# A change to a kernel

A Trainium2 kernel in raw Bass. Each change is traced through the code before it is run; then its result is given, and at the end why.

## The kernel

This version passes the check below.

~~~python
from contextlib import ExitStack
import concourse.bass as bass
from concourse import mybir
F32 = mybir.dt.float32
F32R = mybir.dt.float32r
ALU = mybir.AluOpType
ACT = mybir.ActivationFunctionType
AX_X = mybir.AxisListType.X
P = 128
def gated_xattn_moe(nc, x, ctx, g_xattn, g_ffn, Wq, bq, Wk, bk, Wv, bv, Wo, bo,
                    Wg, bg, W1, b1, W2, b2, out):
    B, NQ, D = x.shape
    _, NK, KD = ctx.shape
    HEADS = 16
    HD = D // HEADS
    SCALE = float(HD) ** -0.5
    LN_EPS, GATE_EPS = 1e-5, 1e-12
    KT = 12
    KP = NK // KT
    HQ = HEADS * NQ
    HALF = HQ // 2
    CR = KD + 2
    GT = 4
    NG = KT // GT
    MT = HQ // P
    MC = 3
    CK = NK // MC
    PAIRS = HEADS // 2
    PQ = 2 * NQ
    VW = 32
    J, R = 4, 2
    TOK = B * NQ
    TT = TOK // P
    NE, HID = W1.shape[0], W1.shape[2]
    SL = HID // P
    CH = TOK // HALF
    TOP = 2
    GATE_STEPS = 19
    SMALL = 15
    assert KT * KP == NK and MT * P == HQ and TT * P == TOK and CH * HALF == TOK
    assert MC * CK == NK and D == P and NQ % TT == 0
    with ExitStack() as stack:
        def sb(name, shape, dt=F32):
            return stack.enter_context(nc.sbuf_tensor(name, shape, dt))
        def psum(name, shape):
            return stack.enter_context(nc.psum_tensor(name, shape, F32))
        def sem(name):
            return stack.enter_context(nc.semaphore(name))
        x1_dram = nc.dram_tensor("x1_scratch", [TOK, D], F32, kind="Internal").ap()
        scores_ps = psum("scores_ps", [P, 2, 2, 512])
        prep_ps = psum("prep_ps", [P, 2, 512])
        pv_ps = psum("pv_ps", [P, 512])
        misc_ps = psum("misc_ps", [P, 512])
        ident = sb("ident", [P, P])
        head_mask = sb("head_mask", [P, HEADS])
        wq = sb("wq", [P, D])
        bq_c = sb("bq_c", [P, 1])
        wk_rows = sb("wk_rows", [CR, D])
        wk_fold = sb("wk_fold", [P, CR])
        wv_rows = sb("wv_rows", [CR, D])
        wv_h = sb("wv_h", [CR, D], F32R)
        wv_l = sb("wv_l", [CR, D], F32R)
        wo = sb("wo", [P, D])
        gate_in = sb("gate_in", [P, 2])
        gate_tanh = sb("gate_tanh", [P, 2])
        bo_b = sb("bo_b", [NQ, D])
        bo_gated = sb("bo_gated", [NQ, D])
        wg = sb("wg", [P, NE])
        wg_h = sb("wg_h", [P, NE], F32R)
        wg_l = sb("wg_l", [P, NE], F32R)
        bg_b = sb("bg_b", [P, NE])
        w1 = [sb(f"w1_{k}", [P, HID]) for k in range(2)]
        w1_h = sb("w1_h", [P, NE, HID], F32R)
        w1_l = sb("w1_l", [P, NE, HID], F32R)
        b1_rows = sb("b1_rows", [NE * SL, P])
        b1_c = sb("b1_c", [P, NE * SL])
        w2 = sb("w2", [P, NE * SL, D])
        b2_r = sb("b2_r", [2 * NE, D])
        b2_h = sb("b2_h", [2 * NE, D], F32R)
        b2_l = sb("b2_l", [2 * NE, D], F32R)
        lower = sb("lower", [P, NE, NE])
        expert_pick = sb("expert_pick", [2 * NE, NE, P], F32R)
        pick_f = sb("pick_f", [2 * NE, NE, P])
        tok = sb("tok", [P, TT, D])
        tok_c = sb("tok_c", [P, TT, D])
        y_sb = tok_c
        gated = tok_c[:].rearrange("p t d -> p (t d)")[:, 0:3 * HALF].rearrange("p (n c) -> p n c", n=3)
        ln_sum = sb("ln_sum", [P, TT])
        ln_mean = sb("ln_mean", [P, TT])
        ln_sq = sb("ln_sq", [P, TT])
        ln_var = sb("ln_var", [P, TT])
        ln_std = sb("ln_std", [P, TT])
        ln_rstd = sb("ln_rstd", [P, TT])
        xnT = sb("xnT", [P, TOK])
        squares = xnT[:].rearrange("p (t d) -> p t d", t=TT)
        qT_all = sb("qT_all", [P, TOK])
        cmp_gt = qT_all[:, 0:HALF * 2].rearrange("p (t n) -> p t n", t=TT)
        cmp_eq = qT_all[:, HALF * 2:].rearrange("p (t n) -> p t n", t=TT)
        gelu = qT_all[:, 0:3 * HALF].rearrange("p (n c) -> p n c", n=3)
        x2_h = sb("x2_h", [P, TOK], F32R)
        x2_l = sb("x2_l", [P, TOK], F32R)
        nat = [sb(f"nat{k}", [KP, KT, CR]) for k in range(2)]
        ctx_h = [sb(f"ctx_h{k}", [CR, KT, KP], F32R) for k in range(2)]
        ctx_l = [sb(f"ctx_l{k}", [CR, KT, KP], F32R) for k in range(2)]
        q_h = [sb(f"q_h{k}", [CR, HQ], F32R) for k in range(2)]
        q_l = [sb(f"q_l{k}", [CR, HQ], F32R) for k in range(2)]
        val = [sb(f"val{k}", [KP, KT, PAIRS, VW]) for k in range(2)]
        prob = [sb(f"prob{k}", [KP, HQ]) for k in range(2)]
        x_res = [sb(f"x_res{k}", [NQ, D]) for k in range(2)]
        x_bo = [sb(f"x_bo{k}", [NQ, D]) for k in range(2)]
        x1 = [sb(f"x1_{k}", [NQ, D]) for k in range(2)]
        q_diag = sb("q_diag", [P, HEADS, NQ])
        part_max = sb("part_max", [P, MT, MC])
        neg_max = sb("neg_max", [P, MT])
        acc = sb("acc", [P, R, 2, NQ])
        den_inv = sb("den_inv", [NQ, HEADS])
        heads = sb("heads", [NQ, D])
        headsT = sb("headsT", [P, NQ])
        logit = sb("logit", [P, TT, NE])
        lmax = sb("lmax", [P, TT])
        lexp = sb("lexp", [P, TT, NE])
        lsum = sb("lsum", [P, TT])
        gates = sb("gates", [P, TT, NE])
        rank = sb("rank", [P, TT, NE])
        gate_hl = sb("gate_hl", [P, TT, 2 * NE], F32R)
        gT2 = sb("gT2", [2 * NE, TOK], F32R)
        small_loaded = sem("small_loaded")
        tok_loaded = sem("tok_loaded")
        w1_loaded = [sem(f"w1_loaded{k}") for k in range(2)]
        w2_loaded = sem("w2_loaded")
        nat_loaded = [sem(f"nat_loaded{k}") for k in range(2)]
        x_res_loaded = [sem(f"x_res_loaded{k}") for k in range(2)]
        x1_stored = [sem(f"x1_stored{k}") for k in range(2)]
        x1_loaded = sem("x1_loaded")
        out_stored = sem("out_stored")
        consts_ready = sem("consts_ready")
        frames_ready = sem("frames_ready")
        ln_step = sem("ln_step")
        ln_act = sem("ln_act")
        xn_transposed = sem("xn_transposed")
        xn_copied = sem("xn_copied")
        q_projected = sem("q_projected")
        q_copied = sem("q_copied")
        wk_transposed = sem("wk_transposed")
        wk_copied = sem("wk_copied")
        weights_split = sem("weights_split")
        tanh_ready = sem("tanh_ready")
        bo_ready = sem("bo_ready")
        ctx_transposed = sem("ctx_transposed")
        ctx_h_ready = sem("ctx_h_ready")
        ctx_l_ready = sem("ctx_l_ready")
        q_diag_ready = sem("q_diag_ready")
        q_folded = sem("q_folded")
        q_h_ready = sem("q_h_ready")
        q_l_ready = sem("q_l_ready")
        max_scored = sem("max_scored")
        max_reduced = sem("max_reduced")
        neg_max_ready = sem("neg_max_ready")
        max_row_done = sem("max_row_done")
        max_row_copied = sem("max_row_copied")
        val_done = sem("val_done")
        val_copied = sem("val_copied")
        scored = sem("scored")
        exp_done = sem("exp_done")
        pv_done = sem("pv_done")
        acc_copied = sem("acc_copied")
        acc_transposed = sem("acc_transposed")
        den_ready = sem("den_ready")
        heads_ready = sem("heads_ready")
        heads_transposed = sem("heads_transposed")
        headsT_copied = sem("headsT_copied")
        projected = sem("projected")
        x_bo_ready = sem("x_bo_ready")
        x1_ready = sem("x1_ready")
        w1_h_ready = sem("w1_h_ready")
        w1_split = sem("w1_split")
        x2_h_ready = sem("x2_h_ready")
        x2_l_ready = sem("x2_l_ready")
        logits_done = sem("logits_done")
        gate_step = sem("gate_step")
        gates_transposed = sem("gates_transposed")
        gates_copied = sem("gates_copied")
        hidden_done = sem("hidden_done")
        gelu_done = sem("gelu_done")
        spread_done = sem("spread_done")
        gated_done = sem("gated_done")
        summed = sem("summed")
        sum_copied = sem("sum_copied")
        y_transposed = sem("y_transposed")
        y_ready = sem("y_ready")
        ctx_v = ctx.rearrange("b (p t) c -> b p t c", t=KT)
        x_tok = x.rearrange("b q d -> (b q) d").rearrange("(p t) d -> p t d", t=TT)
        x1_b = x1_dram.rearrange("(b q) d -> b q d", q=NQ)
        x1_tok = x1_dram.rearrange("(p t) d -> p t d", t=TT)
        out_tok = out.rearrange("b q d -> (b q) d").rearrange("(p t) d -> p t d", t=TT)
        def row(v):
            return v.rearrange("(a n) -> a n", a=1)
        def spread(v, shape):
            return v.to_broadcast(shape)
        def batches(engine, main):
            main(0, 0, True, False)
            with engine.Fori(0, (B - 2) // 2) as i:
                main(2 * i + 1, 1, False, False)
                main(2 * i + 2, 0, False, False)
            main(B - 1, 1, False, True)
        block = stack.enter_context(nc.Block())
        @block.sync
        def _(sp):
            sp.dma_start(tok[:], x_tok).then_inc(tok_loaded, 16)
            for b in range(2):
                sp.dma_start(nat[b][:, :, 1:1 + KD], ctx_v[b]).then_inc(nat_loaded[b], 16)
                sp.dma_start(x_res[b][:], x[b]).then_inc(x_res_loaded[b], 16)
            def load(b, k):
                sp.wait_ge(ctx_transposed, NG * b - NG)
                sp.dma_start(nat[k][:, :, 1:1 + KD], ctx_v[b]).then_inc(nat_loaded[k], 16)
                sp.wait_ge(x_bo_ready, b - 1)
                sp.dma_start(x_res[k][:], x[b]).then_inc(x_res_loaded[k], 16)
            def store(b, k):
                sp.wait_ge(x1_ready, b + 1)
                sp.dma_start(x1_b[b], x1[k][:]).then_inc(x1_stored[k], 16)
            load(2, 0)
            load(3, 1)
            with sp.Fori(0, (B - 4) // 2) as i:
                for k in range(2):
                    load(2 * i + 4 + k, k)
                    store(2 * i + k, k)
            for e in range(NE):
                if e >= 2:
                    sp.wait_ge(w1_split, e - 1)
                sp.dma_start(w1[e % 2][:], W1[e]).then_inc(w1_loaded[e % 2], 16)
            sp.dma_start(w2[:], W2.rearrange("e (s p) d -> p (e s) d", p=P)).then_inc(w2_loaded, 16)
            for b in range(B - 4, B):
                store(b, b % 2)
            for k in range(2):
                sp.wait_ge(x1_stored[k], 16 * (B // 2))
            sp.dma_start(tok[:], x1_tok).then_inc(x1_loaded, 16)
            for n in range(4):
                sp.wait_ge(y_ready, n + 1)
                tiles = slice(4 * n, min(4 * n + 4, TT))
                sp.dma_start(out_tok[:, tiles], y_sb[:, tiles]).then_inc(out_stored, 16)
            sp.wait_ge(out_stored, 64)
        @block.gpsimd
        def _(pool):
            for k in range(2):
                for c in (0, CR - 1):
                    last = nc.gpsimd.memset(nat[k][:, :, c:c + 1], 1.0)
                last.then_inc(frames_ready, 1)
            nc.gpsimd.memset(ident[:], 0.0)
            nc.gpsimd.memset(head_mask[:], 1.0)
            nc.gpsimd.memset(lower[:], 1.0)
            nc.gpsimd.memset(pick_f[:], 0.0).then_inc(frames_ready, 1)
            pool.wait_ge(frames_ready, 3)
            nc.gpsimd.affine_select(out=ident[:], in_=ident[:], compare_op=ALU.not_equal, fill=1.0,
                                    base=0, pattern=[[-1, P]], channel_multiplier=1).then_inc(consts_ready, 1)
            nc.gpsimd.affine_select(out=head_mask[:], in_=head_mask[:], compare_op=ALU.is_ge, fill=0.0,
                                    base=0, pattern=[[-HD, HEADS]], channel_multiplier=1).then_inc(consts_ready, 1)
            pool.wait_ge(consts_ready, 2)
            nc.gpsimd.affine_select(out=head_mask[:], in_=head_mask[:], compare_op=ALU.is_ge, fill=0.0,
                                    base=HD - 1, pattern=[[HD, HEADS]], channel_multiplier=-1).then_inc(consts_ready, 1)
            nc.gpsimd.affine_select(out=lower[:], in_=lower[:], compare_op=ALU.is_gt, fill=0.0,
                                    base=0, pattern=[[1, NE], [-1, NE]], channel_multiplier=0).then_inc(consts_ready, 1)
            nc.gpsimd.affine_select(out=pick_f[:], in_=pick_f[:], compare_op=ALU.not_equal, fill=1.0,
                                    base=0, pattern=[[-1, NE], [0, P]], channel_multiplier=1).then_inc(consts_ready, 1)
            pool.wait_ge(consts_ready, 5)
            nc.gpsimd.affine_select(out=pick_f[:], in_=pick_f[:], compare_op=ALU.not_equal, fill=1.0,
                                    base=-NE, pattern=[[-1, NE], [0, P]], channel_multiplier=1).then_inc(consts_ready, 1)
            pool.wait_ge(consts_ready, 6)
            nc.gpsimd.memset(val[0][:, :, :, HD * 2:VW], 1.0)
            nc.gpsimd.memset(val[1][:, :, :, HD * 2:VW], 1.0).then_inc(frames_ready, 1)
            pool.wait_ge(q_copied, CH)
            pool.wait_ge(bo_ready, 1)
            def diagonal(b, k, first, last):
                if not first:
                    pool.wait_ge(q_folded, 2 * b)
                nc.gpsimd.tensor_tensor(
                    out=q_diag[:],
                    in0=qT_all[:, bass.ds(b * NQ, NQ)].rearrange("p (a q) -> p a q", a=1).to_broadcast([P, HEADS, NQ]),
                    in1=head_mask[:].rearrange("p (h a) -> p h a", a=1).to_broadcast([P, HEADS, NQ]),
                    op=ALU.mult).then_inc(q_diag_ready, 1)
                pool.wait_ge(x_res_loaded[k], 16 * (b // 2) + 16 if isinstance(b, int) else 8 * (b - k) + 16)
                if not (first or isinstance(b, int) and b < 2):
                    pool.wait_ge(x1_ready, b - 1)
                nc.gpsimd.tensor_tensor(out=x_bo[k][:], in0=x_res[k][:], in1=bo_gated[:],
                                        op=ALU.add).then_inc(x_bo_ready, 1)
            diagonal(0, 0, True, False)
            diagonal(1, 1, False, False)
            with pool.Fori(0, (B - 2) // 2) as i:
                for k in range(2):
                    diagonal(2 * i + 2 + k, k, False, False)
            for e in range(NE):
                pool.wait_ge(w1_loaded[e % 2], 16 * (e // 2) + 16)
                nc.gpsimd.tensor_copy(w1_h[:, e], w1[e % 2][:]).then_inc(w1_h_ready, 1)
                pool.wait_ge(w1_h_ready, e + 1)
                nc.gpsimd.tensor_tensor(out=w1_l[:, e], in0=w1[e % 2][:], in1=w1_h[:, e].bitcast(F32),
                                        op=ALU.subtract).then_inc(w1_split, 1)
        @block.scalar
        def _(act):
            act.dma_start(gate_in[:, 0:1], row(g_xattn).to_broadcast([P, 1])).then_inc(small_loaded, 16)
            act.dma_start(gate_in[:, 1:2], row(g_ffn).to_broadcast([P, 1])).then_inc(small_loaded, 16)
            act.dma_start(wq[:], Wq).then_inc(small_loaded, 16)
            act.dma_start(bq_c[:], bq.rearrange("(p a) -> p a", a=1)).then_inc(small_loaded, 16)
            act.dma_start(wk_rows[1:1 + KD, :], Wk).then_inc(small_loaded, 16)
            act.dma_start(wk_rows[CR - 1:CR, :], row(bk)).then_inc(small_loaded, 16)
            act.dma_start(wv_rows[1:1 + KD, :], Wv).then_inc(small_loaded, 16)
            act.dma_start(wv_rows[CR - 1:CR, :], row(bv)).then_inc(small_loaded, 16)
            act.dma_start(bo_b[:], row(bo).to_broadcast([NQ, D])).then_inc(small_loaded, 16)
            act.dma_start(wo[:], Wo).then_inc(small_loaded, 16)
            act.dma_start(wg[:], Wg).then_inc(small_loaded, 16)
            act.dma_start(bg_b[:], row(bg).to_broadcast([P, NE])).then_inc(small_loaded, 16)
            act.dma_start(b1_rows[:], b1.rearrange("e (s p) -> (e s) p", p=P)).then_inc(small_loaded, 16)
            act.dma_start(b2_r[0:NE, :], b2).then_inc(small_loaded, 16)
            act.dma_start(b2_r[NE:2 * NE, :], b2).then_inc(small_loaded, 16)
            act.wait_ge(small_loaded, SMALL * 16)
            def norm_act(n):
                act.wait_ge(ln_step, 8 * n + 3)
                nc.scalar.activation(squares, tok_c[:], ACT.Square).then_inc(ln_act, 1)
                act.wait_ge(ln_step, 8 * n + 5)
                nc.scalar.activation(ln_std[:], ln_var[:], ACT.Sqrt).then_inc(ln_act, 1)
            norm_act(0)
            nc.scalar.activation(gate_tanh[:], gate_in[:], ACT.Tanh).then_inc(tanh_ready, 1)
            act.wait_ge(wk_transposed, 1)
            nc.scalar.activation(b1_c[:], misc_ps[:, P:P + NE * SL], ACT.Copy)
            nc.scalar.activation(wk_fold[:], misc_ps[:, 0:CR], ACT.Copy).then_inc(wk_copied, 1)
            xnT_tok = xnT[:].rearrange("f (p t) -> f t p", t=TT)
            for n in range(4):
                act.wait_ge(xn_transposed, n + 1)
                w = min(4, TT - 4 * n)
                nc.scalar.activation(xnT_tok[:, 4 * n:4 * n + w, :],
                                     scores_ps[:, n // 2, n % 2, 0:w * P].rearrange("f (t p) -> f t p", p=P),
                                     ACT.Copy).then_inc(xn_copied, 1)
            for n in range(CH):
                act.wait_ge(q_projected, n + 1)
                nc.scalar.activation(qT_all[:, n * HALF:(n + 1) * HALF], scores_ps[:, n // 2, n % 2, 0:HALF],
                                     ACT.Identity, bias=bq_c[:]).then_inc(q_copied, 1)
            def ctx_high(b, k, g):
                act.wait_ge(ctx_transposed, NG * b + g + 1)
                nc.scalar.activation(ctx_h[k][:, GT * g:GT * g + GT, :],
                                     prep_ps[0:CR, g % 2, 0:GT * KP].rearrange("c (t p) -> c t p", p=KP),
                                     ACT.Copy).then_inc(ctx_h_ready, 1)
            def q_high(b, k, n):
                act.wait_ge(q_folded, 2 * b + n + 1)
                nc.scalar.activation(q_h[k][:, n * HALF:(n + 1) * HALF], prep_ps[0:CR, 1 - n, 0:HALF],
                                     ACT.Copy).then_inc(q_h_ready, 1)
            def finish_acc(b):
                act.wait_ge(pv_done, KT * b + KT)
                nc.scalar.activation(acc[:].rearrange("p r a q -> p (r a q)"), pv_ps[:, 0:R * PQ],
                                     ACT.Copy).then_inc(acc_copied, 1)
            def finish_heads(b):
                act.wait_ge(heads_transposed, b + 1)
                nc.scalar.activation(headsT[:], misc_ps[:, 0:NQ], ACT.Copy).then_inc(headsT_copied, 1)
            for g in range(NG):
                ctx_high(0, 0, g)
            for n in range(2):
                q_high(0, 0, n)
            def main(b, k, first, last):
                for t in range(KT):
                    act.wait_ge(scored, KT * b + t + 1)
                    if not (first and t < 2):
                        act.wait_ge(pv_done, KT * b + t - 1)
                    nc.scalar.activation(prob[t % 2][:].rearrange("p (n q) -> p n q", n=2),
                                         scores_ps[0:KP, t % 2, :, 0:HALF], ACT.Exp,
                                         scale=SCALE).then_inc(exp_done, 1)
                    if t == 0 and not first:
                        finish_acc(b - 1)
                    if t == 0 and not last:
                        ctx_high(b + 1, 1 - k, 0)
                        ctx_high(b + 1, 1 - k, 1)
                    if t == 1 and not last:
                        ctx_high(b + 1, 1 - k, 2)
                    if t in (2, 3) and not last:
                        q_high(b + 1, 1 - k, t - 2)
                    if t == 3 and not first:
                        finish_heads(b - 1)
            batches(act, main)
            finish_acc(B - 1)
            finish_heads(B - 1)
            norm_act(1)
            for n in range(4):
                act.wait_ge(xn_transposed, 4 + n + 1)
                w = min(4, TT - 4 * n) * P
                nc.scalar.activation(x2_h[:, 512 * n:512 * n + w], scores_ps[:, n // 2, n % 2, 0:w],
                                     ACT.Copy).then_inc(x2_h_ready, 1)
            act.wait_ge(gate_step, 3)
            nc.scalar.activation(lexp[:], logit[:], ACT.Exp).then_inc(ln_act, 1)
            with act.Fori(0, CH) as n:
                for u in range(NE * SL):
                    act.wait_ge(hidden_done, 32 * n + u + 1)
                    if u >= 3:
                        act.wait_ge(gated_done, 32 * n + u - 2)
                    nc.scalar.activation(gelu[:, u % 3, :], scores_ps[:, (u % 4) // 2, u % 2, 0:HALF], ACT.Gelu,
                                         bias=b1_c[:, u:u + 1]).then_inc(gelu_done, 1)
                act.wait_ge(summed, 32 * n + 32)
                nc.scalar.activation(xnT[:, bass.ds(n * HALF, HALF)], pv_ps[:, 0:HALF],
                                     ACT.Copy).then_inc(sum_copied, 1)
        @block.vector
        def _(dve):
            def norm(n):
                nc.vector.reduce_sum(ln_sum[:], tok[:], AX_X).then_inc(ln_step, 1)
                dve.wait_ge(ln_step, 8 * n + 1)
                nc.vector.tensor_scalar(ln_mean[:], ln_sum[:], 1.0 / D, None, ALU.mult).then_inc(ln_step, 1)
                dve.wait_ge(ln_step, 8 * n + 2)
                nc.vector.tensor_tensor(tok_c[:], tok[:],
                                        ln_mean[:].rearrange("p (t a) -> p t a", a=1).to_broadcast([P, TT, D]),
                                        ALU.subtract).then_inc(ln_step, 1)
                dve.wait_ge(ln_act, 2 * n + 1)
                nc.vector.reduce_sum(ln_sq[:], squares, AX_X).then_inc(ln_step, 1)
                dve.wait_ge(ln_step, 8 * n + 4)
                nc.vector.tensor_scalar(ln_var[:], ln_sq[:], 1.0 / D, LN_EPS, ALU.mult, ALU.add).then_inc(ln_step, 1)
                dve.wait_ge(ln_act, 2 * n + 2)
                nc.vector.reciprocal(ln_rstd[:], ln_std[:]).then_inc(ln_step, 1)
                dve.wait_ge(ln_step, 8 * n + 6)
                for half in (slice(0, 8), slice(8, TT)):
                    w = half.stop - half.start
                    nc.vector.tensor_tensor(tok_c[:, half], tok_c[:, half],
                                            ln_rstd[:, half].rearrange("p (t a) -> p t a", a=1).to_broadcast([P, w, D]),
                                            ALU.mult).then_inc(ln_step, 1)
            nc.vector.memset(wk_rows[0:1, :], 0.0)
            nc.vector.memset(wv_rows[0:1, :], 0.0).then_inc(weights_split, 1)
            dve.wait_ge(tok_loaded, 16)
            norm(0)
            dve.wait_ge(small_loaded, SMALL * 16)
            dve.wait_ge(weights_split, 1)
            nc.vector.tensor_copy(wv_h[:], wv_rows[:]).then_inc(weights_split, 1)
            nc.vector.tensor_copy(wg_h[:], wg[:]).then_inc(weights_split, 1)
            nc.vector.tensor_copy(b2_h[:], b2_r[:]).then_inc(weights_split, 1)
            dve.wait_ge(weights_split, 4)
            nc.vector.tensor_tensor(b2_l[:], b2_r[:], b2_h[:].bitcast(F32), ALU.subtract).then_inc(weights_split, 1)
            nc.vector.tensor_tensor(wv_l[:], wv_rows[:], wv_h[:].bitcast(F32), ALU.subtract).then_inc(weights_split, 1)
            nc.vector.tensor_tensor(wg_l[:], wg[:], wg_h[:].bitcast(F32), ALU.subtract).then_inc(weights_split, 1)
            dve.wait_ge(tanh_ready, 1)
            nc.vector.tensor_scalar(bo_gated[:], bo_b[:], gate_tanh[0:NQ, 0:1], None, ALU.mult).then_inc(bo_ready, 1)
            dve.wait_ge(consts_ready, 6)
            nc.vector.tensor_copy(expert_pick[:], pick_f[:]).then_inc(weights_split, 1)
            def ctx_low(b, k, g):
                dve.wait_ge(ctx_h_ready, NG * b + g + 1)
                nc.vector.tensor_tensor(ctx_l[k][:, GT * g:GT * g + GT, :],
                                        prep_ps[0:CR, g % 2, 0:GT * KP].rearrange("c (t p) -> c t p", p=KP),
                                        ctx_h[k][:, GT * g:GT * g + GT, :].bitcast(F32),
                                        ALU.subtract).then_inc(ctx_l_ready, 1)
            def q_low(b, k, n):
                dve.wait_ge(q_h_ready, 2 * b + n + 1)
                nc.vector.tensor_tensor(q_l[k][:, n * HALF:(n + 1) * HALF], prep_ps[0:CR, 1 - n, 0:HALF],
                                        q_h[k][:, n * HALF:(n + 1) * HALF].bitcast(F32),
                                        ALU.subtract).then_inc(q_l_ready, 1)
            def values(b, k, g):
                dve.wait_ge(val_done, NG * b + g + 1)
                nc.vector.tensor_copy(val[k][:, GT * g:GT * g + GT, :, 0:2 * HD],
                                      misc_ps[0:KP, :].rearrange("k (t p d) -> k t p d", t=GT, d=2 * HD)
                                      ).then_inc(val_copied, 1)
            def reduce_tile(b, j):
                for c in range(MC):
                    n = MC * j + c
                    dve.wait_ge(max_scored, MT * MC * b + n + 1)
                    nc.vector.reduce_max(part_max[:, j, c:c + 1], prep_ps[:, (n + 1) % 2, 0:CK],
                                         AX_X).then_inc(max_reduced, 1)
            def negate_max(b):
                dve.wait_ge(max_reduced, MT * MC * (b + 1))
                nc.vector.tensor_reduce(neg_max[:], part_max[:], AX_X, ALU.max, negate=True).then_inc(neg_max_ready, 1)
            def copy_row(b, k):
                dve.wait_ge(max_row_done, b + 1)
                nc.vector.tensor_copy(q_h[k][0:1, 0:512], prep_ps[0:1, 0, :]).then_inc(max_row_copied, 1)
                nc.vector.tensor_copy(q_h[k][0:1, 512:HQ], prep_ps[0:1, 1, 0:HQ - 512]).then_inc(max_row_copied, 1)
            def normalise(b):
                v = misc_ps[0:NQ, :].rearrange("q (r a j w) -> q r a j w", r=R, a=2, j=J)
                dve.wait_ge(acc_transposed, b + 1)
                nc.vector.reciprocal(den_inv[:].rearrange("q (n a) -> q n a", a=1),
                                     misc_ps[0:NQ, :].rearrange("q (n w) -> q n w", w=VW)[:, :, 2 * HD:2 * HD + 1]
                                     ).then_inc(den_ready, 1)
                dve.wait_ge(den_ready, b + 1)
                for a in range(2):
                    for r in range(R):
                        o = heads[:].rearrange("q (r j a d) -> q r a j d", r=R, j=J, a=2)[:, r, a]
                        d = den_inv[:].rearrange("q (r a j w) -> q r a j w", r=R, a=2, w=1)[:, r, a]
                        ins = nc.vector.tensor_tensor(o, v[:, r, a, :, HD * a:HD * a + HD],
                                                      d.to_broadcast([NQ, J, HD]), ALU.mult)
                ins.then_inc(heads_ready, 1)
            def residual(b, k, first):
                dve.wait_ge(projected, b + 1)
                dve.wait_ge(x_bo_ready, b + 1)
                if not first:
                    dve.wait_ge(x1_stored[k], 16 * (b // 2) if isinstance(b, int) else 8 * (b - k))
                nc.vector.scalar_tensor_tensor(out=x1[k][:], in0=misc_ps[0:NQ, 0:D], scalar=gate_tanh[0:NQ, 0:1],
                                               in1=x_bo[k][:], op0=ALU.mult, op1=ALU.add).then_inc(x1_ready, 1)
            for g in range(NG):
                ctx_low(0, 0, g)
            for n in range(2):
                q_low(0, 0, n)
            for j in range(MT):
                if j < NG:
                    values(0, 0, j)
                reduce_tile(0, j)
            negate_max(0)
            copy_row(0, 0)
            def main(b, k, first, last):
                for t in range(KT):
                    if not last:
                        c, m = b + 1, 1 - k
                        if t == 0:
                            ctx_low(c, m, 0)
                            ctx_low(c, m, 1)
                        if t == 1:
                            ctx_low(c, m, 2)
                        if t in (2, 3):
                            q_low(c, m, t - 2)
                        if 4 <= t <= 10:
                            reduce_tile(c, t - 4)
                    if not first:
                        if t == 2:
                            normalise(b - 1)
                        if t == 4:
                            residual(b - 1, 1 - k, isinstance(b, int) and b < 3)
                    if not last and 5 <= t <= 7:
                        values(c, m, t - 5)
                if not last:
                    negate_max(b + 1)
                    copy_row(b + 1, 1 - k)
            batches(dve, main)
            normalise(B - 1)
            residual(B - 1, 1, False)
            dve.wait_ge(x1_loaded, 16)
            norm(1)
            for n in range(4):
                dve.wait_ge(x2_h_ready, n + 1)
                w = min(4, TT - 4 * n) * P
                nc.vector.tensor_tensor(x2_l[:, 512 * n:512 * n + w], scores_ps[:, n // 2, n % 2, 0:w],
                                        x2_h[:, 512 * n:512 * n + w].bitcast(F32), ALU.subtract).then_inc(x2_l_ready, 1)
            steps = [0]
            def step(ins):
                steps[0] += 1
                ins.then_inc(gate_step, 1)
                dve.wait_ge(gate_step, steps[0])
            def over_experts(v):
                return v.rearrange("p (t a) -> p t a", a=1).to_broadcast([P, TT, NE])
            dve.wait_ge(logits_done, 1)
            step(nc.vector.tensor_tensor(logit[:], misc_ps[:, 0:TT * NE].rearrange("p (t e) -> p t e", e=NE),
                                         bg_b[:].rearrange("p (a e) -> p a e", a=1).to_broadcast([P, TT, NE]),
                                         ALU.add))
            step(nc.vector.reduce_max(lmax[:], logit[:], AX_X))
            step(nc.vector.tensor_tensor(logit[:], logit[:], over_experts(lmax[:]), ALU.subtract))
            dve.wait_ge(ln_act, 5)
            step(nc.vector.reduce_sum(lsum[:], lexp[:], AX_X))
            step(nc.vector.reciprocal(lmax[:], lsum[:]))
            step(nc.vector.tensor_tensor(gates[:], lexp[:], over_experts(lmax[:]), ALU.mult))
            other = gates[:].rearrange("p t (a f) -> p t a f", a=1).to_broadcast([P, TT, NE, NE])
            mine = gates[:].rearrange("p t (e a) -> p t e a", a=1).to_broadcast([P, TT, NE, NE])
            gt = cmp_gt.rearrange("p t (e f) -> p t e f", f=NE)
            eq = cmp_eq.rearrange("p t (e f) -> p t e f", f=NE)
            step(nc.vector.tensor_tensor(gt, other, mine, ALU.is_gt))
            step(nc.vector.tensor_tensor(eq, other, mine, ALU.is_equal))
            step(nc.vector.tensor_tensor(cmp_eq, cmp_eq,
                                         lower[:].rearrange("p e f -> p (e f)").rearrange("p (a n) -> p a n", a=1).to_broadcast([P, TT, NE * NE]),
                                         ALU.mult))
            step(nc.vector.tensor_tensor(cmp_gt, cmp_gt, cmp_eq, ALU.add))
            step(nc.vector.reduce_sum(rank[:], gt, AX_X))
            step(nc.vector.tensor_scalar(rank[:], rank[:], TOP - 0.5, None, ALU.is_lt))
            step(nc.vector.tensor_tensor(gates[:], gates[:], rank[:], ALU.mult))
            step(nc.vector.reduce_sum(lsum[:], gates[:], AX_X))
            step(nc.vector.tensor_scalar(lsum[:], lsum[:], GATE_EPS, None, ALU.max))
            step(nc.vector.reciprocal(lmax[:], lsum[:]))
            step(nc.vector.tensor_tensor(gates[:], gates[:], over_experts(lmax[:]), ALU.mult))
            step(nc.vector.tensor_copy(gate_hl[:, :, 0:NE], gates[:]))
            step(nc.vector.tensor_tensor(gate_hl[:, :, NE:2 * NE], gates[:], gate_hl[:, :, 0:NE].bitcast(F32),
                                         ALU.subtract))
            for n in range(4):
                w = min(4, TT - 4 * n) * P
                cols = slice(512 * n, 512 * n + w)
                dve.wait_ge(gates_transposed, n + 1)
                nc.vector.tensor_copy(gT2[:, cols], prep_ps[0:2 * NE, n % 2, 0:w]).then_inc(gates_copied, 1)
            with dve.Fori(0, CH) as n:
                for u in range(NE * SL):
                    dve.wait_ge(gelu_done, 32 * n + u + 1)
                    if u % SL == 0:
                        dve.wait_ge(spread_done, NE * n + u // SL + 1)
                    if u >= 3:
                        dve.wait_ge(summed, 32 * n + u - 2)
                    nc.vector.tensor_tensor(gated[:, u % 3, :], prep_ps[:, (u // SL) % 2, 0:HALF], gelu[:, u % 3, :],
                                            ALU.mult).then_inc(gated_done, 1)
            for n in range(4):
                dve.wait_ge(y_transposed, n + 1)
                w = min(4, TT - 4 * n)
                nc.vector.scalar_tensor_tensor(
                    out=y_sb[:, 4 * n:4 * n + w, :].rearrange("p t d -> p (t d)"),
                    in0=scores_ps[:, n // 2, n % 2, 0:w * P], scalar=gate_tanh[:, 1:2],
                    in1=tok[:, 4 * n:4 * n + w, :].rearrange("p t d -> p (t d)"),
                    op0=ALU.mult, op1=ALU.add).then_inc(y_ready, 1)
        @block.tensor
        def _(pe):
            mm = nc.tensor.matmul
            def transpose_tokens(n0):
                for n in range(4):
                    w = min(4, TT - 4 * n)
                    pe.wait_ge(ln_step, 8 * n0 + (7 if n < 2 else 8))
                    for t in range(4 * n, 4 * n + w):
                        last = nc.tensor.transpose(scores_ps[:, n // 2, n % 2, (t % 4) * P:(t % 4 + 1) * P],
                                                   tok_c[:, t, :], ident[:])
                    last.then_inc(xn_transposed, 1)
            pe.wait_ge(consts_ready, 1)
            pe.wait_ge(small_loaded, SMALL * 16)
            pe.wait_ge(weights_split, 1)
            nc.tensor.transpose(misc_ps[:, 0:CR], wk_rows[:], ident[0:CR, 0:CR])
            nc.tensor.transpose(misc_ps[:, P:P + NE * SL], b1_rows[:], ident[0:NE * SL, 0:NE * SL]
                                ).then_inc(wk_transposed, 1)
            transpose_tokens(0)
            pe.wait_ge(xn_copied, 4)
            for n in range(CH):
                mm(scores_ps[:, n // 2, n % 2, 0:HALF], wq[:], xnT[:, n * HALF:(n + 1) * HALF],
                   start=True, stop=True).then_inc(q_projected, 1)
            pe.wait_ge(wk_copied, 1)
            pe.wait_ge(weights_split, 8)
            pe.wait_ge(frames_ready, 4)
            def ctx_transpose(b, k, g, first):
                if g == 0:
                    pe.wait_ge(nat_loaded[k], 16 * (b // 2) + 16 if isinstance(b, int) else 8 * (b - k) + 16)
                    if not first:
                        pe.wait_ge(max_row_copied, 2 * b)
                if g == 2:
                    pe.wait_ge(ctx_l_ready, NG * b + 1)
                for t in range(GT):
                    last = nc.tensor.transpose(prep_ps[0:CR, g % 2, t * KP:(t + 1) * KP],
                                               nat[k][:, GT * g + t, :], ident[0:KP, 0:KP])
                last.then_inc(ctx_transposed, 1)
            def fold_queries(b, n):
                if n == 0:
                    pe.wait_ge(q_diag_ready, b + 1)
                pe.wait_ge(ctx_l_ready, NG * b + 2 + n)
                mm(prep_ps[0:CR, 1 - n, 0:HALF], wk_fold[:],
                   q_diag[:].rearrange("p h q -> p (h q)")[:, n * HALF:(n + 1) * HALF],
                   start=True, stop=True).then_inc(q_folded, 1)
            def make_values(b, k, g):
                if g == 0:
                    pe.wait_ge(x1_ready, b - 1) if not (isinstance(b, int) and b < 2) else None
                else:
                    pe.wait_ge(val_copied, NG * b + g)
                for t in range(GT):
                    o = misc_ps[0:KP, t * D:(t + 1) * D]
                    mm(o, ctx_h[k][:, GT * g + t, :], wv_h[:], start=True, stop=False)
                    mm(o, ctx_h[k][:, GT * g + t, :], wv_l[:], start=False, stop=False)
                    last = mm(o, ctx_l[k][:, GT * g + t, :], wv_h[:], start=False, stop=True)
                last.then_inc(val_done, 1)
            def max_tile(b, k, j):
                for c in range(MC):
                    n = MC * j + c
                    if n < 2:
                        pe.wait_ge(q_l_ready, 2 * b + n + 1)
                        if n == 0:
                            pe.wait_ge(q_h_ready, 2 * b + 2)
                    else:
                        pe.wait_ge(max_reduced, MT * MC * b + n - 1)
                    mm(prep_ps[:, (n + 1) % 2, 0:CK], q_h[k][:, j * P:(j + 1) * P],
                       ctx_h[k][:].rearrange("c t p -> c (t p)")[:, c * CK:(c + 1) * CK],
                       start=True, stop=True).then_inc(max_scored, 1)
            def max_row(b):
                pe.wait_ge(neg_max_ready, b + 1)
                for j in range(MT):
                    last = nc.tensor.transpose(prep_ps[0:1, j // 4, (j % 4) * P:(j % 4 + 1) * P],
                                               neg_max[:, j:j + 1], ident[:])
                last.then_inc(max_row_done, 1)
            def score_tile(b, k, t, first):
                if t == 0:
                    pe.wait_ge(max_row_copied, 2 * b + 2)
                    pe.wait_ge(q_l_ready, 2 * b + 2)
                if not (first and t < 2):
                    pe.wait_ge(exp_done, KT * b + t - 1)
                for n in range(2):
                    o = scores_ps[0:KP, t % 2, n, 0:HALF]
                    cols = slice(n * HALF, (n + 1) * HALF)
                    mm(o, ctx_h[k][:, t, :], q_h[k][:, cols], start=True, stop=False)
                    mm(o, ctx_h[k][:, t, :], q_l[k][:, cols], start=False, stop=False)
                    last = mm(o, ctx_l[k][:, t, :], q_h[k][:, cols], start=False, stop=True)
                last.then_inc(scored, 1)
            def value_tile(b, k, t, first):
                pe.wait_ge(exp_done, KT * b + t + 1)
                if t == 0:
                    pe.wait_ge(val_copied, NG * b + NG)
                    if not first:
                        pe.wait_ge(acc_copied, b)
                for r in range(R):
                    for j in range(J):
                        p = J * r + j
                        last = mm(pv_ps[VW * j:VW * j + VW, r * PQ:(r + 1) * PQ], val[k][:, t, p, :],
                                  prob[t % 2][:, p * PQ:(p + 1) * PQ], start=(t == 0 and r == 0), stop=(t == KT - 1),
                                  skip_group_check=True)
                last.then_inc(pv_done, 1)
            def await_acc(b, last_batch):
                pe.wait_ge(acc_copied, b + 1)
                if last_batch:
                    pe.wait_ge(x1_ready, b)
                else:
                    pe.wait_ge(val_copied, NG * b + NG + NG)
            def transpose_acc(b):
                for r in range(R):
                    for a in range(2):
                        n = 2 * r + a
                        last = nc.tensor.transpose(misc_ps[0:NQ, n * P:(n + 1) * P], acc[:, r, a, :], ident[:])
                last.then_inc(acc_transposed, 1)
            def transpose_heads(b):
                nc.tensor.transpose(misc_ps[:, 0:NQ], heads[:], ident[0:NQ, 0:NQ]).then_inc(heads_transposed, 1)
            def project(b):
                pe.wait_ge(headsT_copied, b + 1)
                mm(misc_ps[0:NQ, 0:D], headsT[:], wo[:], start=True, stop=True).then_inc(projected, 1)
            for g in range(NG):
                ctx_transpose(0, 0, g, True)
            for n in range(2):
                fold_queries(0, n)
            for j in range(MT):
                if j < NG:
                    make_values(0, 0, j)
                max_tile(0, 0, j)
            max_row(0)
            def main(b, k, first, last):
                c, m = b + 1, 1 - k
                for t in range(KT):
                    if t == 0 and not first:
                        value_tile(b - 1, m, KT - 1, False)
                    score_tile(b, k, t, first)
                    if t == 2 and not first:
                        await_acc(b - 1, False)
                    if t == 3 and not first:
                        pe.wait_ge(heads_ready, b)
                    if not last:
                        if t == 0:
                            ctx_transpose(c, m, 0, False)
                            ctx_transpose(c, m, 1, False)
                        if t == 1:
                            ctx_transpose(c, m, 2, False)
                        if t in (2, 3):
                            fold_queries(c, t - 2)
                        if 4 <= t <= 10:
                            max_tile(c, m, t - 4)
                    if not first:
                        if t == 2:
                            transpose_acc(b - 1)
                        if t == 3:
                            transpose_heads(b - 1)
                        if t == 4:
                            project(b - 1)
                    if not last:
                        if 5 <= t <= 7:
                            make_values(c, m, t - 5)
                        if t == KT - 1:
                            max_row(c)
                    if t >= 1:
                        value_tile(b, k, t - 1, first)
            batches(pe, main)
            value_tile(B - 1, 1, KT - 1, False)
            await_acc(B - 1, True)
            transpose_acc(B - 1)
            pe.wait_ge(heads_ready, B)
            transpose_heads(B - 1)
            project(B - 1)
            transpose_tokens(1)
            pe.wait_ge(x1_ready, B)
            for t in range(TT):
                pe.wait_ge(x2_l_ready, t // 4 + 1)
                o = misc_ps[:, t * NE:(t + 1) * NE]
                mm(o, x2_h[:, t * P:(t + 1) * P], wg_h[:], start=True, stop=False)
                mm(o, x2_h[:, t * P:(t + 1) * P], wg_l[:], start=False, stop=False)
                last = mm(o, x2_l[:, t * P:(t + 1) * P], wg_h[:], start=False, stop=True)
            last.then_inc(logits_done, 1)
            pe.wait_ge(gate_step, GATE_STEPS)
            for n in range(4):
                if n >= 2:
                    pe.wait_ge(gates_copied, n - 1)
                w = min(4, TT - 4 * n)
                for t in range(4 * n, 4 * n + w):
                    last = nc.tensor.transpose(prep_ps[0:2 * NE, n % 2, (t % 4) * P:(t % 4 + 1) * P],
                                               gate_hl[:, t, :].bitcast(F32), ident[:])
                last.then_inc(gates_transposed, 1)
            pe.wait_ge(gates_copied, 4)
            pe.wait_ge(w1_split, NE)
            pe.wait_ge(w2_loaded, 16)
            with pe.Fori(0, CH) as n:
                tokens = bass.ds(n * HALF, HALF)
                def hidden(u):
                    e, s = u // SL, u % SL
                    o = scores_ps[:, (u % 4) // 2, u % 2, 0:HALF]
                    wh = w1_h[:, e, s * P:(s + 1) * P]
                    mm(o, wh, x2_h[:, tokens], start=True, stop=False)
                    mm(o, wh, x2_l[:, tokens], start=False, stop=False)
                    mm(o, w1_l[:, e, s * P:(s + 1) * P], x2_h[:, tokens], start=False, stop=True
                       ).then_inc(hidden_done, 1)
                def accumulate(u):
                    mm(pv_ps[:, 0:HALF], w2[:, u, :], gated[:, u % 3, :], start=False, stop=(u == NE * SL - 1)
                       ).then_inc(summed, 1)
                for u in range(NE * SL):
                    if u >= 4:
                        pe.wait_ge(gelu_done, 32 * n + u - 3)
                    if u % SL == 0 and u >= 2 * SL:
                        pe.wait_ge(gated_done, 32 * n + u - SL)
                    if u == 2:
                        pe.wait_ge(sum_copied, n)
                    hidden(u)
                    if u % SL == 0:
                        e = u // SL
                        mm(prep_ps[:, e % 2, 0:HALF], expert_pick[:, e, :], gT2[:, tokens],
                           start=True, stop=True).then_inc(spread_done, 1)
                    if u == 2:
                        mm(pv_ps[:, 0:HALF], b2_h[:], gT2[:, tokens], start=True, stop=False)
                        mm(pv_ps[:, 0:HALF], b2_l[:], gT2[:, tokens], start=False, stop=False)
                    if u >= 2:
                        pe.wait_ge(gated_done, 32 * n + u - 1)
                        accumulate(u - 2)
                for u in (NE * SL - 2, NE * SL - 1):
                    pe.wait_ge(gated_done, 32 * n + u + 1)
                    accumulate(u)
            pe.wait_ge(sum_copied, CH)
            for n in range(4):
                w = min(4, TT - 4 * n)
                for t in range(4 * n, 4 * n + w):
                    last = nc.tensor.transpose(scores_ps[:, n // 2, n % 2, (t % 4) * P:(t % 4 + 1) * P],
                                               xnT[:, t * P:(t + 1) * P], ident[:])
                last.then_inc(y_transposed, 1)
_INS = ['x', 'ctx_768', 'g_xattn', 'g_ffn', 'L0_xattn_Wq', 'L0_xattn_bq', 'L0_xattn_Wk', 'L0_xattn_bk',
        'L0_xattn_Wv', 'L0_xattn_bv', 'L0_xattn_Wo', 'L0_xattn_bo', 'L0_ffn_Wg', 'L0_ffn_bg', 'L0_ffn_W1',
        'L0_ffn_b1', 'L0_ffn_W2', 'L0_ffn_b2']
_OUT = ((32, 56, 128), 'float32')
def kernel(**inputs):
    import numpy as _np
    import concourse.bacc as _bacc
    from concourse import mybir as _mybir
    from concourse.bass_utils import run_bass_kernel_spmd as _run
    nc = _bacc.Bacc("TRN2", target_bir_lowering=False, num_devices=1)
    arrays, args = {}, []
    for name in _INS:
        a = _np.ascontiguousarray(inputs[name])
        arrays[f"in_{name}_dram"] = a
        args.append(nc.dram_tensor(f"in_{name}_dram", a.shape, _mybir.dt.from_np(a.dtype), kind="ExternalInput").ap())
    shape, dtype = _OUT
    out = nc.dram_tensor("out_0_dram", shape, _mybir.dt.from_np(_np.dtype(dtype)), kind="ExternalOutput").ap()
    gated_xattn_moe(nc, *args, out)
    r = _run(nc, [arrays], core_ids=[0])
    return r.results[0]["out_0_dram"]
~~~

## The check

Each version is built for the chip and then run in the instruction-level simulator with its race detector on. The run must end, and the outputs must be finite and agree with the reference within bounds. A version can fail by a data race, a semaphore race, a deadlock, NaN or inf, wrong values, a read of memory that it has not written, or a refusal by the build. The simulator fills memory that was never written with NaN and refuses most reads of bytes that still belong to an earlier tile.

## Change 1, to the kernel above

~~~diff
--- before.py
+++ after.py
@@ -269,7 +269,7 @@
             nc.gpsimd.memset(val[1][:, :, :, HD * 2:VW], 1.0).then_inc(frames_ready, 1)
             pool.wait_ge(q_copied, CH)
             pool.wait_ge(bo_ready, 1)
-            def diagonal(b, k, first, last):
+            def diagonal(b, k, first):
                 if not first:
                     pool.wait_ge(q_folded, 2 * b)
                 nc.gpsimd.tensor_tensor(
@@ -280,13 +280,14 @@
                 pool.wait_ge(x_res_loaded[k], 16 * (b // 2) + 16 if isinstance(b, int) else 8 * (b - k) + 16)
                 if not (first or isinstance(b, int) and b < 2):
                     pool.wait_ge(x1_ready, b - 1)
+                    pool.wait_ge(x1_stored[k], 8 * (b - k))
                 nc.gpsimd.tensor_tensor(out=x_bo[k][:], in0=x_res[k][:], in1=bo_gated[:],
                                         op=ALU.add).then_inc(x_bo_ready, 1)
-            diagonal(0, 0, True, False)
-            diagonal(1, 1, False, False)
+            diagonal(0, 0, True)
+            diagonal(1, 1, False)
             with pool.Fori(0, (B - 2) // 2) as i:
                 for k in range(2):
-                    diagonal(2 * i + 2 + k, k, False, False)
+                    diagonal(2 * i + 2 + k, k, False)
             for e in range(NE):
                 pool.wait_ge(w1_loaded[e % 2], 16 * (e // 2) + 16)
                 nc.gpsimd.tensor_copy(w1_h[:, e], w1[e % 2][:]).then_inc(w1_h_ready, 1)
@@ -474,11 +475,9 @@
                         ins = nc.vector.tensor_tensor(o, v[:, r, a, :, HD * a:HD * a + HD],
                                                       d.to_broadcast([NQ, J, HD]), ALU.mult)
                 ins.then_inc(heads_ready, 1)
-            def residual(b, k, first):
+            def residual(b, k):
                 dve.wait_ge(projected, b + 1)
                 dve.wait_ge(x_bo_ready, b + 1)
-                if not first:
-                    dve.wait_ge(x1_stored[k], 16 * (b // 2) if isinstance(b, int) else 8 * (b - k))
                 nc.vector.scalar_tensor_tensor(out=x1[k][:], in0=misc_ps[0:NQ, 0:D], scalar=gate_tanh[0:NQ, 0:1],
                                                in1=x_bo[k][:], op0=ALU.mult, op1=ALU.add).then_inc(x1_ready, 1)
             for g in range(NG):
@@ -508,7 +507,7 @@
                         if t == 2:
                             normalise(b - 1)
                         if t == 4:
-                            residual(b - 1, 1 - k, isinstance(b, int) and b < 3)
+                            residual(b - 1, 1 - k)
                     if not last and 5 <= t <= 7:
                         values(c, m, t - 5)
                 if not last:
@@ -516,7 +515,7 @@
                     copy_row(b + 1, 1 - k)
             batches(dve, main)
             normalise(B - 1)
-            residual(B - 1, 1, False)
+            residual(B - 1, 1)
             dve.wait_ge(x1_loaded, 16)
             norm(1)
             for n in range(4):
@@ -788,7 +787,7 @@
                     if u % SL == 0 and u >= 2 * SL:
                         pe.wait_ge(gated_done, 32 * n + u - SL)
                     if u == 2:
-                        pe.wait_ge(sum_copied, n)
+                        pe.wait_ge(gelu_done, 32 * n + 1)
                     hidden(u)
                     if u % SL == 0:
                         e = u // SL
~~~

### Trace

1. The hunks, in order.
 - Pool, `def diagonal(b, k, first)`: the unused `last` parameter goes.
 - Pool, `diagonal`: a new `pool.wait_ge(x1_stored[k], 8 * (b - k))` stands in front of the add that writes `x_bo[k]` and increments `x_bo_ready`. The calls lose an argument.
 - DVE, `residual(b, k)`: the wait on `x1_stored[k]` before the write of `x1[k]` goes, with the `first` parameter.
 - DVE, the two `residual` calls lose an argument.
 - PE, expert loop at `u == 2`: `sum_copied >= n` becomes `gelu_done >= 32 * n + 1`, in front of `hidden(2)` and the `start=True` bias matmul into `pv_ps[:, 0:HALF]`.

2. Signatures. `diagonal(0, 0, True)`, `diagonal(1, 1, False)` and the loop call `diagonal(2 * i + 2 + k, k, False)` each pass three arguments to three parameters. `residual(b - 1, 1 - k)` and `residual(B - 1, 1)` pass two to two. The name `last` was not read in the body of `diagonal`. Nothing fails at build here.

3. Sizes: B = 32, NQ = 56, HEADS = 16, so HQ = 896, HALF = 448, TOK = 1792, CH = 4. NG = 12 // 4 = 3. HID is not printed, but the passing loop's 32 per trip fixes NE * SL = 32.

4. The value of the new wait. `x1_stored[k]` gains 16 per store of parity k: `sp.dma_start(x1_b[b], x1[k][:]).then_inc(x1_stored[k], 16)`. For b = 2, k = 0 it asks 8 * 2 = 16, so store(0). For b = 3, k = 1 it asks 8 * 2 = 16, so store(1). For a middle b = 16, k = 0 it asks 128, so stores 0, 2, ..., 14. For the last, b = 31, k = 1, it asks 240, so stores 1 to 29. Each is store b - 2. Batches 0 and 1 skip the branch: batch 0 by `first`, batch 1 by the int test.

5. Does that still guard the overwrite of `x1[k]`? `residual(b)` waits `x_bo_ready >= b + 1`, whose last increment is the add of batch b, issued behind the new wait for store b - 2. That store's full 16 means its bytes have landed, by the Trainium skill's DMA page, and store b - 2 is the last reader of `x1[k]` before `residual(b)`. The transfer of the guard is sound as ordering. The question left is whether store b - 2 can complete before the add of batch b.

6. The SP queue in program order. After the initial loads it runs `load(2, 0)`, `load(3, 1)`, then the loop with `load(2 * i + 4 + k, k)` followed by `store(2 * i + k, k)`. First trip, k = 0: load(4, 0), then store(0, 0). So store(0, 0) is not issued until the waits of load(4, 0) have passed.

7. The waits of load(2, 0): `ctx_transposed >= 3 * 2 - 3 = 3`, met by batch 0's three transposes, and `x_bo_ready >= 1`, met by `diagonal(0)`. Load(3, 1): `ctx_transposed >= 6`, which PE reaches in its main for batch 0, and `x_bo_ready >= 2`, met by `diagonal(1)`. Neither touches the new wait, so SP arrives at load(4, 0).

8. The waits of load(4, 0): `sp.wait_ge(ctx_transposed, NG * b - NG)` is 9, the transposes of batch 2, and then `sp.wait_ge(x_bo_ready, b - 1)` is 3. The purpose is that `x_res[0]` must have been read by the add of batch 2 before it is refilled. The third increment of `x_bo_ready` comes only from `diagonal(2, 0, False)`; the semaphore has one incrementer, the Pool add, once per batch.

9. Can `diagonal(2)` reach that increment? Its steps: `q_folded >= 4`, given by PE's folds of batches 0 and 1; the `q_diag` multiply; `x_res_loaded[0] >= 8 * 2 + 16 = 32`, given by load(2, 0); `x1_ready >= 1`, given by residual(0) in DVE's main of batch 1. Then the new `x1_stored[0] >= 16`. That semaphore is incremented only by `store(b, 0)`, and its first increment is store(0, 0).

10. The two sides together. Pool at batch 2 waits for store(0, 0). SP cannot issue store(0, 0) before `x_bo_ready >= 3` passes in load(4, 0). The third `x_bo_ready` is behind Pool's wait. Each waits on the other. Is there another store earlier on SP, or another queue that stores `x1`? The only other call is `for b in range(B - 4, B): store(b, b % 2)`, after the loop. No other `x1_stored` increment is printed. The cycle closes with certain values and does not depend on timing.

11. Did the replaced form have the same cycle? There, `x1_stored` was waited on by `residual(2)` on DVE, which is after `x_bo_ready` of batch 2. Load(4, 0) passed at `x_bo_ready` = 3 without DVE's wait, store(0) went out on `x1_ready >= 1`, and `residual(2)` then passed. The move to Pool puts the wait upstream of the increment that SP needs.

12. What runs before the stop? DVE makes residual(0) and residual(1), which write `x1[0]` and `x1[1]` for the first time, with no earlier reader. `q_diag` for batch 2 is written before the blocked wait, so PE can fold batch 2; residual(2) then blocks on `x_bo_ready >= 3`. Batch 3's fold blocks on `q_diag_ready >= 4`, since Pool is stuck. No unguarded overwrite of `x1[k]` is reached, so no race arrives ahead of the stall.

13. The PE hunk. For n = 0, `gelu_done >= 1` is the gelu of `hidden(0)`, already issued: no cycle. For n = 1 the wait is 33, the first gelu of trip 1. On ACT that gelu follows `activation(xnT..., pv_ps[:, 0:HALF])` of trip 0 in program order, and the Trainium skill describes the ScalarE queue as strict FIFO. The last trip, n = 3, asks 97, again a gelu behind the copy of trip 2. Whether FIFO issue is enough for a detector that follows completion, the skill's PSUM page leaves less explicit, and the point is a weak one. It lies past the attention loop, which the cycle of step 10 never lets finish.

14. Weighing. The certain fault is the cycle between Pool's `x1_stored[0] >= 16` at batch 2 and SP's `x_bo_ready >= 3` in load(4, 0), ahead of store(0, 0). It holds on every schedule and comes first. The `pv_ps` hand-over in the expert loop ranks below it, since it is only doubtful and is unreachable. The forecast is that the run stalls with Pool, SP, DVE, PE and ACT all waiting.

Verdict before the run: it deadlocks (chance of passing: 2 in 100).

### Result

The version deadlocked.

~~~text
DeadlockException: Deadlock detected!
simulate(): machine quiescent with 13 timeline(s) still parked — deadlock:
  Core 0: SP waits for PL, PL waits for SP.
  The program has branches, so an instruction said to be still to come may never run.
  Core 0: SP is stuck at I-3448 (FusedRegOps, just before kernel.py:217): x_bo_ready (Sem150) is 2 and must be >= 3. PL I-228 (TensorTensor, kernel.py:284) would add 1, but PL is stuck at it; 1 more instruction would add to it.
  Core 0: PL is stuck at I-228 (TensorTensor, kernel.py:284): x1_stored0 (Sem109) is 0 and must be >= 16. SP I-99 (DMACopy, kernel.py:220) would add 16, but comes 4 instructions after I-3448
~~~

## Trying a fix

Step 10 found this cycle: SP's `x_bo_ready` (2 of 3) is load(4, 0), Pool's `x1_stored0` (0 of 16) is `diagonal(2)`. Each store must precede its paired load; likewise stores 28 and 29 must precede the W1 loads, whose `w1_split` waits follow all Pool diagonals.

~~~diff
--- before.py
+++ after.py
@@ -223,6 +223,8 @@
             with sp.Fori(0, (B - 4) // 2) as i:
                 for k in range(2):
+                    store(2 * i + k, k)
                     load(2 * i + 4 + k, k)
-                    store(2 * i + k, k)
+            for b in range(B - 4, B):
+                store(b, b % 2)
             for e in range(NE):
                 if e >= 2:
@@ -230,6 +232,4 @@
                 sp.dma_start(w1[e % 2][:], W1[e]).then_inc(w1_loaded[e % 2], 16)
             sp.dma_start(w2[:], W2.rearrange("e (s p) d -> p (e s) d", p=P)).then_inc(w2_loaded, 16)
-            for b in range(B - 4, B):
-                store(b, b % 2)
             for k in range(2):
                 sp.wait_ge(x1_stored[k], 16 * (B // 2))
~~~

Store b - 2 now waits only on `x1_ready` and on earlier loads, none of which needs the add of batch b, so Pool advances through batch 31 and then splits W1. All counts stay the same. The risk is the PE hunk that the stall hid: `gelu_done` must order the earlier `pv_ps` copy. Both are ACT instructions in order, and `wk_copied` already covers the preceding `b1_c` copy that way in the passing kernel. Chance of passing: 88 in 100.

The patched version passed the check.

The patched version passes, so the new order ends the stall with Pool's wait kept; it was not run on a chip. No run tested the `gelu_done` hunk alone.

Two claims are too strong. "Each store must precede its paired load": preceding its `x_bo_ready` wait suffices. "must precede the W1 loads" holds only from e = 2, the first to wait on `w1_split`. The code fixes NE at 8: `cmp_gt` has 896 / 14 = 64 columns per token tile, viewed as NE by NE. The patch over-orders: it also puts each `nat` refill of the loop behind a store, and the loads of e = 0 and 1 behind the last four stores.

## Why change 1 failed

The rule comes from the code: a wait that needs an increment which itself comes only after that wait, on its own queue or through other queues, can never pass. Before the change the `x1_stored` wait sat in `residual(2)`, after the `x_bo_ready` increment, so SP could pass and store. Now `x1` stays guarded through `x_bo_ready`. A chip would hang too; the Trainium skill's hang page names unsatisfiable semaphore waits as a cause.

The trace in hindsight. The forecast was right, by the true cause: step 10 closes the cycle, after steps 8 and 9 find both ends.

Step 12 is false where it has DVE make residual(1), and in "residual(2) then blocks on `x_bo_ready >= 3`"; residual(0) is made. PE stops in main(2) at t = 2, where batch 3's fold needs `q_diag_ready >= 4` and Pool has given 3. DVE then waits in `q_low(3, ...)` at t = 2, so residual(1), at t = 4, and residual(2), in main(3), are never reached.

Step 13's doubt about `gelu_done` is not reached by the failing run. The patched version keeps that wait and passes. Step 10 quotes the tail's stores, but the trace did not examine the `W1` loads in front of them.

To carry over. When a wait moves to an engine ahead of one of its increments, follow that increment to each queue that awaits it, and on through any further queues, and check whether an increment that the moved wait needs comes only behind such a wait, in the loop and in its tail.
